# A change to a kernel

A Trainium2 kernel in raw Bass. Each change is traced through the code before it is run; then its result is given, and at the end why.

## The inputs

The reference program's inputs, by name, type and shape:

~~~text
x: float32 [64, 128, 128]
ctx_768: float32 [64, 77, 96]
L0_xattn_w_q: float32 [128, 1024]
L0_xattn_w_kv: float32 [96, 2048]
L0_xattn_w_out: float32 [1024, 128]
L0_xattn_b_out: float32 [128]
L0_ffn_router_w: float32 [8, 128]
L0_ffn_w1: float32 [8, 176, 128]
L0_ffn_w2: float32 [8, 128, 176]
L0_ffn_w3: float32 [8, 176, 128]
L0_ffn_sw1: float32 [176, 128]
L0_ffn_sw2: float32 [128, 176]
L0_ffn_sw3: float32 [176, 128]
~~~

## The kernel

This version passes the check below. Parts that the changes do not touch are left out, as marked.

~~~python
import numpy as np
import concourse.bass as bass
from concourse import mybir
from contextlib import ExitStack
NB, NQ, D = 64, 128, 128
NK, DC = 77, 96
H, DH = 16, 64
E, I, TOPK = 8, 176, 2
GB = 4
NG = NB // GB
HK = H * NK
KR = 96
FU = (E + 1) * I
FC = -(-FU // 128)
FP = FC * 128
FL = FU - (FC - 1) * 128
SP = [(0, 6), (6, 12), (12, 16)]
CP = [(0, GB), (GB, 34), (34, NB)]
OP = [(0, 6), (6, 11), (11, 16)]
GR = 16
EPS = 1e-5
VBOOST = 128.0
TINY = 2.0 ** -60
BIG = 3.0e38
def program(nc, x_d, ctx_d, wq_d, wk_d, wv_d, wo_d, bo_d, rw_d, w1_d, w3_d, w2_d, sel_d,
            ident_d, rank_d, out_d):
    F, R, HF, BF, U = (mybir.dt.float32, mybir.dt.float32r, mybir.dt.float16, mybir.dt.bfloat16,
                       mybir.dt.uint32)
    ACT, ALU, AX = mybir.ActivationFunctionType, mybir.AluOpType, mybir.AxisListType
    ds = bass.ds
    stack = ExitStack()
    with stack:
        def sb(name, shape, dt=F):
            return stack.enter_context(nc.sbuf_tensor(name, shape, dt))
        def bank(name):
            return stack.enter_context(nc.psum_tensor(name, [128, 512], F))
        def sem(name):
            return stack.enter_context(nc.semaphore(name))
        X = sb("X", [128, NB, D])
        ctx_rows = sb("ctx_raw", [128, NB * NK])
# ... lines 41 to 51 left out
        P = sb("P", [128, 2, HK])
        v_hi = sb("v_hi", [KR, 2, H, DH + 1], HF)
        v_lo = sb("v_lo", [KR, 2, H, DH + 1], HF)
        O = sb("O", [128, 2, H * DH])
        OT = sb("OT", [128, 2, 8, NQ])
# ... lines 57 to 62 left out
        ve = sb("ve", [128, 1])
        rstd = sb("rstd", [128, 2])
        half = sb("half", [128, 4])
        ident = sb("ident", [128, 128])
        w1_hi = sb("w1_hi", [128, FP], R)
        w1_lo = sb("w1_lo", [128, FP], R)
        w3_hi = sb("w3_hi", [128, FP - 128], R)
        w3_lo = sb("w3_lo", [128, FP - 128], R)
        rw = sb("rw", [128, E])
        rw_hi = sb("rw_hi", [128, E], R)
        rw_lo = sb("rw_lo", [128, E], R)
        sel = sb("sel", [128, FP], BF)
        amax = sb("amax", [128, 4])
        amall = sb("amall", [128, 4])
        sc = sb("sc", [128, 8])
        rank = sb("rank", [128, GB, E])
        gT = sb("gT", [128, 2 * GB * NQ], BF)
        NT = GB * NQ
        LAG = 3
        HS, HP = 3, LAG
        with ExitStack() as phase_a:
            def early(name, shape, dt=F):
                return phase_a.enter_context(nc.sbuf_tensor(name, shape, dt))
            G = early("G", [128, 2 * GB, H, NK])
# ... lines 87 to 98 left out
        P_flat = P[:, :, :].rearrange("p a n -> p (a n)")
        wv_raw, wo_raw = P_flat[0:DC, 0:H * DH], P_flat[:, H * DH:2 * H * DH]
        w1_raw = pt_hi[:, :, :].rearrange("p a n -> p (a n)").bitcast(F)
        w3_raw = pt_lo[:, :, :].rearrange("p a n -> p (a n)").bitcast(F)
        G_flat = G[:, :, :, :].rearrange("p b h k -> p (b h k)")
        w2_raw = hid[:, :, :].rearrange("p c n -> p (c n)")[:, 0:FP]
        x2T_hi, x2T_lo = a_hi, a_lo
        x2 = ctx_rows[:, 0:NT].rearrange("p (b n) -> p b n", b=GB)
        gate_rows = ctx_rows[:, NT:2 * NT].rearrange("p (b n) -> p b n", b=GB)
        lgT = ctx_rows[0:E, 2 * NT:3 * NT]
        small = ctx_rows[:, 3 * NT:4 * NT]
        y_T = OT[:, 1, :, :].rearrange("p c n -> p (c n)")[:, 0:NT]
        SB = [bank(f"S{p}") for p in range(3)]
        QB = [bank(f"Q{p}") for p in range(2)]
        WB = [bank(f"W{p}") for p in range(3)]
        names = ("ld_x0 ld_x1 ld_x2 ld_ctx0 ld_ctx1 ld_ctx2 ld_qk0 ld_qk1 ld_wv ld_wo ld_w1 ld_w3 ld_rw ld_id ld_sel ld_w2 ld_bo "
                 "ld_rank st_out amax_zero amax_done amax_all scale_step wv_lo_done wo_done a_mm a_hi_done a_lo_done wv_hi_done "
                 "w1_hi_done w3_hi_done w2_hi_done w2_lo_done rw_hi_done w_lo_done half_set ones_set pt_zero "
                 "s_S s_V s_G s_O s_PT s_T s_out s_xT "
                 "a_G a_Vhi a_exp a_PThi a_T a_xT a_cg a_cv "
                 "d_max d_sub d_Vlo d_rec d_On d_PTlo d_res d_bn d_aggr d_xln d_cg d_cv p_ve p_rstd p_xb "
                 "b_x2T b_lgT b_lg b_gT b_a b_b b_g b_y b_yt "
                 "c_x2hi c_lgT c_gT c_silu c_hid c_yT r_hid v_x2lo v_bn v_aggr v_x2 v_gate v_step v_gated v_hid v_out q_rstd q_ve gt_zero").split()
        s = {n: sem(n) for n in names}
        FIRST, LOOP0, LOOP1, LAST = -GB, GB, NB - 2 * GB, NB + 1
        HEAD = NB - GB
        def on(t, lo, hi):
            return not isinstance(t, int) or lo <= t < hi
        def at_slot(t, *which):
            return isinstance(t, int) and t in which
        def wait(eng, name, value):
            if not isinstance(value, int) or value > 0:
                eng.wait_ge(s[name], value)
        def apart(eng):
            eng.nop(nofuse=True)
        def buffer(c, n):
            return c % n if c < FC - 1 else n
        def past(g, c, n):
            return FC * g + (0 if c == FC - 1 else c - n + (c >= n))
        def slots(eng, slot):
            for t in range(FIRST, LOOP0):
                slot(t, t % GB)
            with eng.Fori(1, LOOP1 // GB) as g:
                for j in range(GB):
                    slot(g * GB + j, j)
            for t in range(LOOP1, LAST + 1):
                slot(t, t % GB)
        def q_bank(j, c):
            return (5 * j + (0, 1, 3, 4)[c]) % 2
        def misc(g):
            return WB[0] if isinstance(g, int) and g == 0 else QB[1]
        def up_banks(c):
            if c in (0, FC - 1):
                return SB[(2, 0)[c > 0]], SB[0]
            return (SB[0], SB[2]) if c % 2 == 0 else (SB[1], QB[0])
        def x_bank(j):
            return (5 * j + 2) % 2
        block = stack.enter_context(nc.Block())
        @block.sync
        def _(sp):
# ... lines 159 to 167 left out
            sp.dma_start(X[:, 0:GB, :], x_d[:, 0:GB, :]).then_inc(s["ld_x0"], 16)
            sp.dma_start(ident[:, :], ident_d).then_inc(s["ld_id"], 16)
            sp.dma_start(bo[:, :], bo_d).then_inc(s["ld_bo"], 16)
            sp.dma_start(rw[:, :], rw_d).then_inc(s["ld_rw"], 16)
            sp.dma_start(wo_raw, wo_d).then_inc(s["ld_wo"], 16)
            sp.dma_start(X[:, GB:2 * GB, :], x_d[:, GB:2 * GB, :]).then_inc(s["ld_x1"], 16)
            sp.dma_start(X[:, 2 * GB:, :], x_d[:, 2 * GB:, :]).then_inc(s["ld_x2"], 16)
            sp.dma_start(rank[:, :, :], rank_d).then_inc(s["ld_rank"], 16)
            sp.wait_ge(s["s_S"], 3 * HEAD)
            sp.dma_start(w2_raw, w2_d).then_inc(s["ld_w2"], 16)
            with sp.Fori(0, NG) as g:
                sp.wait_ge(s["v_out"], g + 1)
                sp.dma_start(out_d[:, ds(g * GB, GB), :], X[:, ds(g * GB, GB), :]).then_inc(s["st_out"], 16)
            sp.wait_ge(s["st_out"], 16 * NG)
        @block.gpsimd
        def _(pool):
            pool.dma_start(sel[:, :], sel_d).then_inc(s["ld_sel"], 16)
            pool.memset(half[:, :], -0.5).then_inc(s["half_set"], 1)
            pool.memset(amax[:, :], 0.0).then_inc(s["amax_zero"], 1)
            pool.memset(v_lo[:, :, :, :], 0.0).then_inc(s["ones_set"], 1)
            pool.memset(v_hi[:, :, :, :], 1.0).then_inc(s["ones_set"], 1)
            pool.wait_ge(s["amax_done"], 4)
            nc.gpsimd.partition_all_reduce(amall[:, :], amax[:, :], 128, bass.bass_isa.ReduceOp.max).then_inc(s["amax_all"], 1)
            pool.wait_ge(s["half_set"], 1)
            def spread(g):
                pool.wait_ge(s["v_aggr"], g + 1)
                apart(pool)
                pool.tensor_scalar(small[:, 12:12 + GB], small[:, 1:2 * GB:2], EPS, 1.0, ALU.add, ALU.mult).then_inc(s["q_ve"], 1)
                pool.wait_ge(s["q_ve"], g + 1)
                pool.tensor_tensor(small[:, 8:8 + GB], small[:, 12:12 + GB], half[:, :], ALU.pow).then_inc(s["q_rstd"], 1)
            def slot(t, j):
                if on(t, -2, NB - 2):
                    wait(pool, "d_aggr", t + 3)
                    apart(pool)
                    pool.tensor_scalar(ve[:, 0:1], mv[:, j % 2, 1:2], EPS, 1.0, ALU.add, ALU.mult).then_inc(s["p_ve"], 1)
                    pool.wait_ge(s["p_ve"], t + 3)
                    pool.tensor_tensor(rstd[:, j % 2:j % 2 + 1], ve[:, 0:1], half[:, 0:1], ALU.pow).then_inc(s["p_rstd"], 1)
                if at_slot(t, FIRST + 3):
                    pool.wait_ge(s["w_lo_done"], 2)
                    pool.wait_ge(s["p_rstd"], 2)
                    pool.memset(w1_raw[64:KR, :], 0.0).then_inc(s["pt_zero"], 1)
                    pool.memset(w3_raw[64:KR, :], 0.0).then_inc(s["pt_zero"], 1)
                    pool.wait_ge(s["pt_zero"], 2)
                if on(t, 1, NB + 1):
                    if isinstance(t, int):
                        pool.wait_ge(s[("ld_x0", "ld_x1", "ld_x2")[min((t - 1) // GB, 2)]], 16)
                    if at_slot(t, 1):
                        pool.wait_ge(s["ld_bo"], 16)
                    if at_slot(t, LOOP0 - 1):
                        pool.wait_ge(s["ld_x2"], 16)
                    wait(pool, "d_res", t - 2)
                    k = (j + 1) % 2
                    pool.tensor_tensor(xb[:, k:k + 1, :], X[:, ds(t - 1, 1), :], bo[:, :].rearrange("p (a n) -> p a n", a=1),
                                       ALU.add).then_inc(s["p_xb"], 1)
                if at_slot(t, HEAD):
                    spread(0)
            slots(pool, slot)
            def group(g, more):
                for c in range(FC):
                    pool.wait_ge(s["c_hid"], FC * g + c + 1)
                    k = buffer(c, HP)
                    pool.tensor_tensor(hid_lo[:, k, :], hid[:, buffer(c, HS), :], hid_hi[:, k, :].bitcast(F),
                                       ALU.subtract).then_inc(s["r_hid"], 1)
                    if more and c == 0:
                        spread(g + 1)
            group(0, True)
            with pool.Fori(1, NG - 1) as g:
                group(g, True)
            group(NG - 1, False)
        @block.scalar
        def _(act):
            for q in range(4):
                act.wait_ge(s["a_mm"], q + 1)
                act.activation(a_hi[0:DC, q * 512:(q + 1) * 512], [*SB, QB[0]][q][0:DC, :], ACT.Copy,
                               scale=DH ** -0.5).then_inc(s["a_hi_done"], 1)
            def x2_high(g):
                act.wait_ge(s["b_x2T"], g + 1)
                wait(act, "b_a", FC * (g - 1))
                apart(act)
                act.activation(x2T_hi[:, ds(g % 2 * NT, NT)], misc(g)[:, :], ACT.Copy).then_inc(s["c_x2hi"], 1)
            def logits_out(g):
                act.wait_ge(s["b_lgT"], g + 1)
                act.activation(lgT, misc(g)[0:E, :], ACT.Copy).then_inc(s["c_lgT"], 1)
            def gates_out(g):
                act.wait_ge(s["b_gT"], g + 1)
                apart(act)
                act.activation(gT[:, ds(g % 2 * NT, NT)], misc(g)[:, :], ACT.Copy).then_inc(s["c_gT"], 1)
            def slot(t, j):
                def context_high(t):
                    if isinstance(t, int):
                        act.wait_ge(s["ld_ctx0" if t == FIRST else "ld_ctx1"], 16)
                        if t == 0:
                            act.wait_ge(s["ld_ctx2"], 16)
                    wait(act, "s_G", 4 * (t + 4))
                    apart(act)
                    act.activation(cg_hi[:, :], ctx_raw[:, ds((t + 4) * NK, GB * NK)], ACT.Copy).then_inc(s["a_cg"], 1)
                if at_slot(t, FIRST):
                    context_high(t)
                if on(t, -1, NB - 1):
                    wait(act, "s_V", 2 * t)
                    apart(act)
                    act.activation(cv_hi[:, (j + 1) % 2, :], ctx_raw[:, ds((t + 1) * NK, NK)], ACT.Copy).then_inc(s["a_cv"], 1)
                def v_high(k):
                    wait(act, "s_V", 2 * t + k + 1)
                    if k == 0:
                        wait(act, "s_O", 3 * (t - 1))
                    act.activation(v_hi[0:NK, j % 2, 8 * k:8 * k + 8, 0:DH],
                                   WB[k][0:NK, :].rearrange("p (h n) -> p h n", h=8), ACT.Copy).then_inc(s["a_Vhi"], 1)
                def exps(p):
                    lo, hi = SP[p]
                    wait(act, "d_sub", 3 * t + p + 1)
                    act.activation(P[:, j % 2, lo * NK:hi * NK], P[:, j % 2, lo * NK:hi * NK], ACT.Exp).then_inc(s["a_exp"], 1)
                def g_out(k):
                    wait(act, "s_G", 4 * (t + 4) + k + 1)
                    if k == 0 and j == 0:
                        wait(act, "s_S", 3 * t)
                    half_ = (t // GB + 1) % 2 if isinstance(t, int) else ((t + 4) // GB) % 2
                    apart(act)
                    act.activation(G[:, ds(half_ * GB, GB), 4 * j + k, :],
                                   WB[(2, 0, 1, 0)[k]][:, 0:GB * NK].rearrange("p (b n) -> p b n", b=GB),
                                   ACT.Copy).then_inc(s["a_G"], 1)
                def pt_high(c):
                    wait(act, "s_PT", 4 * t + c + 1)
                    if c == 0:
                        wait(act, "s_O", 3 * (t - 1))
                        if at_slot(t, 0, 1):
                            act.wait_ge(s["pt_zero"], 2)
                    act.activation(pt_hi[0:NK, j % 2, c * 512:(c + 1) * 512], QB[q_bank(j, c)][0:NK, :],
                                   ACT.Copy).then_inc(s["a_PThi"], 1)
                def oT(k):
                    wait(act, "s_T", 2 * (t - 1) + k + 1)
                    wait(act, "s_out", t - 2)
                    act.activation(OT[:, (j + 1) % 2, 4 * k:4 * k + 4, :],
                                   WB[1 + k][:, :].rearrange("p (c n) -> p c n", c=4), ACT.Copy).then_inc(s["a_T"], 1)
                now, gon, old = on(t, 0, NB), on(t, FIRST, NB - GB), on(t, 1, NB + 1)
                if now:
# ... lines 304 to 316 left out
                if on(t, -1, NB - 1):
                    wait(act, "s_xT", t + 2)
                    wait(act, "s_S", 3 * t)
                    act.activation(xT[:, (j + 1) % 2, :], QB[x_bank(j)][:, 0:NQ], ACT.Copy).then_inc(s["a_xT"], 1)
                if gon:
                    g_out(3)
                if on(t + 1, FIRST, NB - GB) and j == GB - 1:
                    context_high(t + 1)
                if now:
                    pt_high(2); pt_high(3)
                if old:
                    oT(0); oT(1)
                if at_slot(t, HEAD + 2):
                    x2_high(0)
                if at_slot(t, HEAD + 3):
                    logits_out(0)
                if at_slot(t, HEAD + 4):
                    act.wait_ge(s["ld_w2"], 16)
                    act.wait_ge(s["s_S"], 3 * NB)
                    act.activation(w2_hi[:, :], w2_raw, ACT.Copy).then_inc(s["w2_hi_done"], 1)
                if at_slot(t, FIRST, FIRST + 1):
                    w, hi, raw = (("w1", w1_hi, w1_raw), ("w3", w3_hi, w3_raw))[t - FIRST]
                    act.wait_ge(s["ld_" + w], 16)
                    act.activation(hi[:, :], raw[:, 0:hi.shape[1]], ACT.Copy).then_inc(s[w + "_hi_done"], 1)
                if at_slot(t, FIRST + 1):
                    act.wait_ge(s["ld_rw"], 16)
                    act.activation(rw_hi[:, :], rw[:, :], ACT.Copy).then_inc(s["rw_hi_done"], 1)
                if at_slot(t, FIRST + 2):
                    act.wait_ge(s["scale_step"], 7)
                    act.wait_ge(s["ld_wv"], 16)
                    act.activation(wv_hi[:, :], wv_raw, ACT.Copy, scale=sc[0:DC, 4:5]).then_inc(s["wv_hi_done"], 1)
                    act.wait_ge(s["ld_wo"], 16)
                    act.activation(wo[:, :, :], wo_raw.rearrange("p (c n) -> p c n", c=8), ACT.Copy,
                                   scale=sc[:, 5:6]).then_inc(s["wo_done"], 1)
            slots(act, slot)
            def chunk(g, c):
                wait(act, "v_gated", FC * g + max(c - 1, 0))
                act.wait_ge(s["b_a"], FC * g + c + 1)
                act.activation(silu[:, c % 2, :], up_banks(c)[0][:, :], ACT.Silu).then_inc(s["c_silu"], 1)
            def hid_high(g, c):
                wait(act, "b_y", past(g, c, HP))
                act.wait_ge(s["v_hid"], FC * g + c + 1)
                act.activation(hid_hi[:, buffer(c, HP), :], hid[:, buffer(c, HS), :], ACT.Copy).then_inc(s["c_hid"], 1)
            def result_out(g):
                act.wait_ge(s["b_y"], FC * (g + 1))
                act.activation(y_T, WB[2][:, :], ACT.Copy).then_inc(s["c_yT"], 1)
            def group(g, more):
                for c in range(FC):
                    if c == LAG and (not isinstance(g, int) or g > 0):
                        result_out(g - 1)
                    chunk(g, c)
                    if more and c == 12:
                        gates_out(g + 1)
                    if c > 0:
                        hid_high(g, c - 1)
                    elif not isinstance(g, int) or g > 0:
                        hid_high(g - 1, FC - 1)
                    if more and c == 4:
                        x2_high(g + 1)
                    if more and c == 5:
                        logits_out(g + 1)
            gates_out(0)
            group(0, True)
            with act.Fori(1, NG - 1) as g:
                group(g, True)
            group(NG - 1, False)
            hid_high(NG - 1, FC - 1)
            result_out(NG - 1)
        @block.vector
        def _(dve):
            for q in range(4):
                dve.wait_ge(s["a_hi_done"], q + 1)
                dve.scalar_tensor_tensor(a_lo[0:DC, q * 512:(q + 1) * 512], [*SB, QB[0]][q][0:DC, :], DH ** -0.5,
                                         a_hi[0:DC, q * 512:(q + 1) * 512].bitcast(F), ALU.mult,
                                         ALU.subtract).then_inc(s["a_lo_done"], 1)
            def scales():
                dve.wait_ge(s["amax_zero"], 1)
                for k, (name, of) in enumerate((("ctx0", 0), ("wv", 3), ("ctx1", 1), ("ctx2", 2))):
                    dve.wait_ge(s["ld_" + name], 16)
                    data = wv_raw if of == 3 else ctx_raw[:, CP[of][0] * NK:CP[of][1] * NK]
                    dve.tensor_reduce(amax[0:DC, of:of + 1], data, AX.X, ALU.max,
                                      apply_absolute_value=True).then_inc(s["amax_done"], 1)
                dve.wait_ge(s["amax_all"], 1)
                dve.tensor_reduce(sc[:, 0:1], amall[:, 0:3], AX.X, ALU.max).then_inc(s["scale_step"], 1)
# ... lines 401 to 412 left out
            def step(ins, g):
                ins.then_inc(s["v_step"], 1)
                steps.append(1)
                dve.wait_ge(s["v_step"], g * STEPS + len(steps))
            STEPS = 15
            def moments(g):
                for i in range(GB):
                    dve.bn_stats(small[:, 16 + 6 * i:22 + 6 * i],
                                 X[:, ds(g * GB + i, 1), :].rearrange("p a n -> p (a n)")).then_inc(s["v_bn"], 1)
                dve.wait_ge(s["v_bn"], GB * (g + 1))
                apart(dve)
                for i in range(GB):
                    last = dve.bn_aggr(small[:, 2 * i:2 * i + 2], small[:, 16 + 6 * i:22 + 6 * i])
                last.then_inc(s["v_aggr"], 1)
            def norm(g):
                wait(dve, "b_x2T", g)
                dve.wait_ge(s["v_aggr"], g + 1)
                dve.wait_ge(s["q_rstd"], g + 1)
                for i in range(GB):
                    last = dve.tensor_scalar(x2[:, i:i + 1, :], X[:, ds(g * GB + i, 1), :], small[:, 2 * i:2 * i + 1],
                                             small[:, 8 + i:9 + i], ALU.subtract, ALU.mult)
                last.then_inc(s["v_x2"], 1)
            def x2_low(g):
                dve.wait_ge(s["c_x2hi"], g + 1)
                dve.tensor_tensor(x2T_lo[:, ds(g % 2 * NT, NT)], misc(g)[:, :], x2T_hi[:, ds(g % 2 * NT, NT)].bitcast(F),
                                  ALU.subtract).then_inc(s["v_x2lo"], 1)
            at = [64 + 32 * i for i in range(8)]
            tile = lambda n: small[:, at[n]:at[n] + GB * E].rearrange("p (b e) -> p b e", e=E)
            lg, eq, pick, pick2, rest, part = (tile(n) for n in range(6))
            bf, bf2 = (small[:, at[n]:at[n] + GB * E // 2].bitcast(BF).rearrange("p (b e) -> p b e", e=E) for n in (6, 7))
            best, best_rank = small[:, 48:48 + GB], small[:, 52:52 + GB]
            hi, mid, lo = (gate_rows[:, :, GR * n:GR * n + E] for n in range(3))
            def wide(tiles):
                return tiles.unsqueeze(2).broadcast_to([128, GB, E])
            def ties(of, g):
                step(dve.tensor_reduce(best, of, AX.X, ALU.max), g)
                step(dve.tensor_tensor(eq, of, wide(best), ALU.is_equal), g)
            def first(into, g):
                step(dve.tensor_tensor(eq, eq, rank[:, :, :], ALU.mult), g)
                step(dve.tensor_reduce(best_rank, eq, AX.X, ALU.max), g)
                step(dve.tensor_tensor(into, eq, wide(best_rank), ALU.is_equal), g)
            PARTS = 6
            def gates(g, part_):
                if part_ == 0:
                    steps.clear()
                    dve.wait_ge(s["b_lg"], g + 1)
                    step(dve.tensor_copy(lg, misc(g)[:, 0:GB * E].rearrange("p (b e) -> p b e", e=E)), g)
                    ties(lg, g)
# ... lines 461 to 476 left out
                    dve.tensor_tensor(part, pick, bf, ALU.subtract).then_inc(s["v_gate"], 1)
                    dve.tensor_copy(hi, bf).then_inc(s["v_gate"], 1)
                    dve.wait_ge(s["v_gate"], 5 * g + 2)
                    dve.tensor_copy(bf2, part).then_inc(s["v_gate"], 1)
                    dve.wait_ge(s["v_gate"], 5 * g + 3)
                    dve.tensor_tensor(lo, part, bf2, ALU.subtract).then_inc(s["v_gate"], 1)
                    dve.tensor_copy(mid, bf2).then_inc(s["v_gate"], 1)
            def slot(t, j):
                def context_low(t):
                    wait(dve, "a_cg", (t + 8) // GB)
                    dve.tensor_tensor(cg_lo[:, :], ctx_raw[:, ds((t + 4) * NK, GB * NK)], cg_hi[:, :].bitcast(F),
                                      ALU.subtract).then_inc(s["d_cg"], 1)
                if at_slot(t, FIRST):
                    context_low(t)
                def piece_max(p):
                    lo, hi = SP[p]
                    wait(dve, "s_S", 3 * t + p + 1)
                    dve.tensor_reduce(top[:, j % 2, lo:hi], SB[p][:, 0:(hi - lo) * NK].rearrange("p (h k) -> p h k", k=NK),
                                      AX.X, ALU.max).then_inc(s["d_max"], 1)
                def piece_sub(p):
                    lo, hi = SP[p]
                    wait(dve, "d_max", 3 * t + p + 1)
                    if p == 0:
                        wait(dve, "s_PT", 4 * (t - 1))
                        if at_slot(t, 0, 1):
                            dve.wait_ge(s["wv_lo_done"], 1)
                            dve.wait_ge(s["wo_done"], 1)
                    dve.tensor_tensor(P[:, j % 2, lo * NK:hi * NK].rearrange("p (h k) -> p h k", k=NK),
                                      SB[p][:, 0:(hi - lo) * NK].rearrange("p (h k) -> p h k", k=NK),
                                      top[:, j % 2, lo:hi].unsqueeze(2).broadcast_to([128, hi - lo, NK]),
                                      ALU.subtract).then_inc(s["d_sub"], 1)
                def v_low(k):
                    wait(dve, "a_Vhi", 2 * t + k + 1)
                    dve.tensor_tensor(v_lo[0:NK, j % 2, 8 * k:8 * k + 8, 0:DH],
                                      WB[k][0:NK, :].rearrange("p (h n) -> p h n", h=8),
                                      v_hi[0:NK, j % 2, 8 * k:8 * k + 8, 0:DH], ALU.subtract).then_inc(s["d_Vlo"], 1)
                def piece(p):
                    lo, hi = OP[p]
                    return SB[p][:, 0:(hi - lo) * (DH + 1)].rearrange("p (h n) -> p h n", n=DH + 1)
                def sums(p):
                    lo, hi = OP[p]
                    wait(dve, "s_O", 3 * (t - 1) + p + 1)
                    dve.reciprocal(rec[:, (j + 1) % 2, lo:hi].unsqueeze(2), piece(p)[:, :, DH:DH + 1]).then_inc(s["d_rec"], 1)
                def normed(p):
                    lo, hi = OP[p]
                    wait(dve, "d_rec", 3 * (t - 1) + p + 1)
                    wait(dve, "s_T", 2 * (t - 2))
                    dve.tensor_tensor(O[:, (j + 1) % 2, lo * DH:hi * DH].rearrange("p (h n) -> p h n", n=DH),
                                      piece(p)[:, :, 0:DH],
                                      rec[:, (j + 1) % 2, lo:hi].unsqueeze(2).broadcast_to([128, hi - lo, DH]),
                                      ALU.mult).then_inc(s["d_On"], 1)
                def pt_low(c):
                    wait(dve, "a_PThi", 4 * t + c + 1)
                    dve.tensor_tensor(pt_lo[0:NK, j % 2, c * 512:(c + 1) * 512], QB[q_bank(j, c)][0:NK, :],
                                      pt_hi[0:NK, j % 2, c * 512:(c + 1) * 512], ALU.subtract).then_inc(s["d_PTlo"], 1)
# ... lines 532 to 550 left out
                if on(t, -1, NB - 1):
                    wait(dve, "a_cv", t + 2)
                    dve.tensor_tensor(cv_lo[:, (j + 1) % 2, :], ctx_raw[:, ds((t + 1) * NK, NK)],
                                      cv_hi[:, (j + 1) % 2, :].bitcast(F), ALU.subtract).then_inc(s["d_cv"], 1)
                if on(t, -2, NB - 2):
                    if isinstance(t, int):
                        dve.wait_ge(s[("ld_x0", "ld_x1", "ld_x2")[min((t + 2) // GB, 2)]], 16)
                    if at_slot(t, LOOP0 - 1):
                        dve.wait_ge(s["ld_x2"], 16)
                    dve.bn_stats(bn[:, :], X[:, ds(t + 2, 1), :].rearrange("p a n -> p (a n)")).then_inc(s["d_bn"], 1)
                    dve.wait_ge(s["d_bn"], t + 3)
                    apart(dve)
# ... lines 563 to 565 left out
                if at_slot(t, HEAD):
                    dve.memset(gate_rows[:, :, :], 0.0).then_inc(s["gt_zero"], 1)
                    moments(0)
                    dve.wait_ge(s["gt_zero"], 1)
                    dve.memset(gate_rows[:, :, E:E + 1], 1.0).then_inc(s["gt_zero"], 1)
                if at_slot(t, HEAD + 1):
                    norm(0)
                if on(t, 0, NB):
                    pt_low(2); pt_low(3)
                if at_slot(t, HEAD + 2):
                    x2_low(0)
                if at_slot(t, HEAD + 4):
                    dve.wait_ge(s["ld_rank"], 16)
                    for part_ in range(PARTS - 1):
                        gates(0, part_)
                if at_slot(t, FIRST):
                    scales()
                if at_slot(t, FIRST + 1, FIRST + 2):
                    w, hi, lo, raw = (("w1", w1_hi, w1_lo, w1_raw), ("w3", w3_hi, w3_lo, w3_raw))[t - FIRST - 1]
                    dve.wait_ge(s[w + "_hi_done"], 1)
                    dve.tensor_tensor(lo[:, :], raw[:, 0:hi.shape[1]], hi[:, :].bitcast(F), ALU.subtract).then_inc(s["w_lo_done"], 1)
                if at_slot(t, FIRST + 2):
                    dve.wait_ge(s["rw_hi_done"], 1)
                    dve.tensor_tensor(rw_lo[:, :], rw[:, :], rw_hi[:, :].bitcast(F), ALU.subtract).then_inc(s["w_lo_done"], 1)
                    dve.wait_ge(s["wv_hi_done"], 1)
                    dve.scalar_tensor_tensor(wv_lo[:, :], wv_raw, sc[0:DC, 4:5], wv_hi[:, :].bitcast(F), ALU.mult,
                                             ALU.subtract).then_inc(s["wv_lo_done"], 1)
            slots(dve, slot)
            def chunk(g, c, more):
                wait(dve, "r_hid", past(g, c, HS))
                if c == 0:
                    wait(dve, "v_hid", FC * g)
                dve.wait_ge(s["b_g"], FC * g + c + 1)
                dve.wait_ge(s["c_silu"], FC * g + c + 1)
                dve.tensor_tensor(gated[:, c % 2, :], WB[c % 2][:, :], silu[:, c % 2, :], ALU.mult).then_inc(s["v_gated"], 1)
                if more and c >= FC - 1 - PARTS and c < FC - 1:
                    gates(g + 1, c - (FC - 1 - PARTS))
                if c < FC - 1:
                    dve.wait_ge(s["b_b"], (FC - 1) * g + c + 1)
                dve.wait_ge(s["v_gated"], FC * g + c + 1)
                if c < FC - 1:
                    out, up, gate = hid[:, buffer(c, HS), :], up_banks(c)[1][:, :], gated[:, c % 2, :]
                else:
                    out, up, gate = hid[0:64, HS, :], up_banks(c)[1][64:128, :], gated[0:64, c % 2, :]
                dve.tensor_tensor(out, up, gate, ALU.mult).then_inc(s["v_hid"], 1)
            def group(g, more):
                for c in range(FC):
                    chunk(g, c, more)
                    if more and c == 0:
                        moments(g + 1)
                    if more and c == 2:
                        norm(g + 1)
                    if c == LAG and (not isinstance(g, int) or g > 0):
                        result(g - 1)
                    if more and c == 4:
                        x2_low(g + 1)
            def result(g):
                dve.wait_ge(s["b_yt"], g + 1)
                dve.tensor_tensor(X[:, ds(g * GB, GB), :], QB[1][:, :].rearrange("p (b n) -> p b n", b=GB),
                                  X[:, ds(g * GB, GB), :], ALU.add).then_inc(s["v_out"], 1)
            gates(0, PARTS - 1)
            dve.wait_ge(s["w2_hi_done"], 1)
            dve.wait_ge(s["s_O"], 3 * NB)
            dve.tensor_tensor(w2_lo[:, :], w2_raw, w2_hi[:, :].bitcast(F), ALU.subtract).then_inc(s["w2_lo_done"], 1)
            dve.wait_ge(s["w2_lo_done"], 1)
            dve.memset(hid[64:128, HS, :], 0.0)
            group(0, True)
# ... lines 633 to 637 left out
        def _(pe):
            for q in range(4):
                pe.wait_ge(s["ld_qk0" if q == 0 else "ld_qk1"], 32)
                for i in range(4):
                    h = 4 * q + i
                    last = pe.matmul([*SB, QB[0]][q][0:DC, i * D:(i + 1) * D], wk_raw[:, h * DC:(h + 1) * DC],
                                     wq_raw[:, h * D:(h + 1) * D], start=True, stop=True)
                last.then_inc(s["a_mm"], 1)
            pe.wait_ge(s["a_lo_done"], 4)
            def three(out, w_hi, w_lo, m_hi, m_lo):
                pe.matmul(out, w_hi, m_hi, start=True, stop=False)
                pe.matmul(out, w_hi, m_lo, start=False, stop=False)
                return pe.matmul(out, w_lo, m_hi, start=False, stop=True)
            def x2_turn(g):
                pe.wait_ge(s["v_x2"], g + 1)
                wait(pe, "v_out", g - 1)
                for i in range(GB):
                    last = pe.transpose(misc(g)[:, i * NQ:(i + 1) * NQ], x2[:, i, :], ident[:, :])
                last.then_inc(s["b_x2T"], 1)
            def logits(g):
                pe.wait_ge(s["v_x2lo"], g + 1)
                at = ds(g % 2 * NT, NT)
                three(misc(g)[0:E, :], rw_hi[:, :], rw_lo[:, :], x2T_hi[:, at], x2T_lo[:, at]).then_inc(s["b_lgT"], 1)
            def logits_turn(g):
                pe.wait_ge(s["c_lgT"], g + 1)
                apart(pe)
                for i in range(GB):
                    last = pe.transpose(misc(g)[:, i * E:(i + 1) * E], lgT[:, i * NQ:(i + 1) * NQ], ident[0:E, 0:E])
                last.then_inc(s["b_lg"], 1)
            def gates_turn(g):
                pe.wait_ge(s["v_gate"], 5 * g + 5)
                for i in range(GB):
                    last = pe.transpose(misc(g)[:, i * NQ:(i + 1) * NQ], gate_rows[:, i, :], ident[:, :])
                last.then_inc(s["b_gT"], 1)
            def slot(t, j):
                def scores():
                    wait(pe, "a_xT", t + 1)
                    wait(pe, "a_G", 4 * (t - j) + 16)
                    half_ = (t // GB) % 2 if isinstance(t, int) else (t // GB) % 2
                    for p, (lo, hi) in enumerate(SP):
                        wait(pe, "d_On", 3 * (t - 2) + p + 1)
                        pe.matmul(SB[p][:, 0:(hi - lo) * NK], xT[:, j % 2, :],
                                  G_flat[:, ds((half_ * GB + j) * HK + lo * NK, (hi - lo) * NK)],
                                  start=True, stop=True).then_inc(s["s_S"], 1)
                def values(k):
                    wait(pe, "d_cv", t + 1)
                    if k == 0 and at_slot(t, HEAD + 3):
                        pe.wait_ge(s["v_x2lo"], 1)
                    if k == 0:
                        wait(pe, "a_G", 4 * (t + 4) if on(t, FIRST, NB - GB) else 4 * (NB - GB))
                    else:
                        wait(pe, "a_T", 2 * (t - 2) + 1)
                    if at_slot(t, 0):
                        pe.wait_ge(s["wv_lo_done"], 1)
                        pe.wait_ge(s["a_G"], 16)
                    cols = slice(k * 512, (k + 1) * 512)
                    three(WB[k][0:NK, :], cv_hi[:, j % 2, :], cv_lo[:, j % 2, :], wv_hi[:, cols],
                          wv_lo[:, cols]).then_inc(s["s_V"], 1)
# ... lines 696 to 708 left out
                def pv(p):
# ... lines 710 to 715 left out
                    if p == 0:
                        wait(pe, "d_PTlo", 4 * t)
                        wait(pe, "d_Vlo", 2 * t)
                        if at_slot(t, 1):
                            pe.wait_ge(s["ones_set"], 2)
                    for i, h in enumerate(range(lo, hi)):
                        out = SB[p][:, i * (DH + 1):(i + 1) * (DH + 1)]
# ... lines 723 to 727 left out
                def p_turn(c):
                    wait(pe, "a_exp", 3 * t + (1, 2, 2, 3)[c])
                    if c < 3:
                        wait(pe, "d_PTlo", 4 * t + (-1, 0, 2)[c])
                    elif on(t, -1, NB - 1):
                        wait(pe, "a_xT", t + 2)
                    else:
                        wait(pe, "d_PTlo", 4 * t + 1)
                    for i in range(4):
                        h = 4 * c + i
                        last = pe.transpose(QB[q_bank(j, c)][0:NK, i * NQ:(i + 1) * NQ],
                                            P[:, j % 2, h * NK:(h + 1) * NK], ident[:, :])
                    last.then_inc(s["s_PT"], 1)
                def o_turn(k):
                    wait(pe, "d_On", 3 * (t - 1) + k + 2)
                    if k == 0:
                        if on(t, FIRST, NB - GB):
                            wait(pe, "a_G", 4 * (t + 4) + 3)
                        elif on(t, 0, NB):
                            wait(pe, "d_Vlo", 2 * t + 2)
                        else:
                            wait(pe, "a_T", 2 * (t - 2) + 1)
                    else:
                        wait(pe, "d_res", t - 1)
                    for i in range(4):
                        c = 4 * k + i
                        last = pe.transpose(WB[1 + k][:, i * NQ:(i + 1) * NQ], O[:, (j + 1) % 2, c * 128:(c + 1) * 128], ident[:, :])
                    last.then_inc(s["s_T"], 1)
                def project():
                    wait(pe, "a_T", 2 * (t - 1))
                    if on(t, FIRST, NB - GB):
                        wait(pe, "a_G", 4 * (t + 4) + 1)
                    if at_slot(t, 2):
                        pe.wait_ge(s["wo_done"], 1)
                    for c in range(8):
                        last = pe.matmul(WB[2][:, 0:D], OT[:, j % 2, c, :], wo[:, c, :], start=(c == 0), stop=(c == 7))
                    last.then_inc(s["s_out"], 1)
                now, gon, old = on(t, 0, NB), on(t, FIRST, NB - GB), on(t, 1, NB + 1)
                if now:
# ... lines 767 to 781 left out
                if on(t, -1, NB - 1):
                    wait(pe, "d_xln", t + 2)
                    if at_slot(t, -1):
                        pe.wait_ge(s["ld_id"], 16)
                    wait(pe, "d_PTlo", 4 * t + 1)
                    pe.transpose(QB[x_bank(j)][:, 0:NQ], xln[:, (j + 1) % 2, :], ident[:, :]).then_inc(s["s_xT"], 1)
                if gon:
                    g_piece(3)
                if now:
                    p_turn(2); p_turn(3)
                if old:
                    o_turn(0); o_turn(1)
                if at_slot(t, HEAD + 2, HEAD + 3):
                    pe.wait_ge(s["d_Vlo"], 2 * t + 1)
                    (x2_turn, logits)[t - HEAD - 2](0)
                if at_slot(t, HEAD + 4):
                    logits_turn(0)
            slots(pe, slot)
            def up(g, c):
                at, cols = ds(g % 2 * NT, NT), slice(c * 128, (c + 1) * 128)
                before = FC * g + max(c - 1, 0)
                last = c == FC - 1
                if c in (0, 2):
                    wait(pe, "v_hid", FC * g + c - (2 if c == 0 else 1))
                else:
                    wait(pe, "c_silu", before)
                three(up_banks(c)[0][:, :], w1_hi[:, cols], w1_lo[:, cols], x2T_hi[:, at], x2T_lo[:, at]).then_inc(s["b_a"], 1)
                if c == 0:
                    pe.wait_ge(s["c_gT"], g + 1)
                wait(pe, "v_gated", before)
                pe.matmul(WB[c % 2][:, :], sel[:, cols], gT[:, at], start=True, stop=True).then_inc(s["b_g"], 1)
                if last:
                    return
                wait(pe, "v_hid", before)
                three(up_banks(c)[1][:, :], w3_hi[:, cols], w3_lo[:, cols], x2T_hi[:, at], x2T_lo[:, at]).then_inc(s["b_b"], 1)
            def down(g, c):
                if c == 0:
                    wait(pe, "c_yT", g)
                pe.wait_ge(s["r_hid"], FC * g + c + 1)
                k, cols, first, final = buffer(c, HP), slice(c * 128, (c + 1) * 128), c == 0, c == FC - 1
                pe.matmul(WB[2][:, :], w2_hi[:, cols], hid_hi[:, k, :], start=first, stop=False)
                pe.matmul(WB[2][:, :], w2_hi[:, cols], hid_lo[:, k, :], start=False, stop=False)
                pe.matmul(WB[2][:, :], w2_lo[:, cols], hid_hi[:, k, :], start=False, stop=final).then_inc(s["b_y"], 1)
            def result_turn(g):
                pe.wait_ge(s["c_yT"], g + 1)
                for i in range(GB):
                    last = pe.transpose(QB[1][:, i * NQ:(i + 1) * NQ], y_T[:, i * D:(i + 1) * D], ident[:, :])
                last.then_inc(s["b_yt"], 1)
            def group(g, more):
                for c in range(FC):
                    up(g, c)
                    if more and c == 12:
                        gates_turn(g + 1)
                    if c >= LAG:
                        down(g, c - LAG)
                    elif not isinstance(g, int) or g > 0:
                        down(g - 1, FC - LAG + c)
                    if c == LAG and (not isinstance(g, int) or g > 0):
                        result_turn(g - 1)
                    if more and c == 4:
                        x2_turn(g + 1)
                    if more and c == 5:
                        logits(g + 1)
                    if more and c == 6:
                        logits_turn(g + 1)
            pe.wait_ge(s["w_lo_done"], 3)
            pe.wait_ge(s["ld_sel"], 16)
            pe.wait_ge(s["d_PTlo"], 4 * NB)
            pe.wait_ge(s["a_T"], 2 * NB)
            pe.wait_ge(s["d_On"], 3 * NB)
            pe.wait_ge(s["d_res"], NB)
            gates_turn(0)
            pe.wait_ge(s["w2_lo_done"], 1)
            group(0, True)
            with pe.Fori(1, NG - 1) as g:
# ... lines 857 to 861 left out
def kernel(x, ctx_768, L0_xattn_w_q, L0_xattn_w_kv, L0_xattn_w_out, L0_xattn_b_out, L0_ffn_router_w,
# ... lines 863 to 896 left out
    ins = [nc.dram_tensor(n + "_in", a.shape, mybir.dt.from_np(a.dtype), kind="ExternalInput").ap() for n, a in arrays.items()]
    out = nc.dram_tensor("y_out", (128, NB, D), mybir.dt.float32, kind="ExternalOutput").ap()
# ... lines 899 to 902 left out
~~~

## The check

Each version is built for the chip and then run in the instruction-level simulator with its race detector on. The run must end, and the outputs must be finite and agree with the reference within bounds. A version can fail by a data race, a semaphore race, a deadlock, NaN or inf, wrong values, a read of memory that it has not written, or a refusal by the build. The simulator fills memory that was never written with NaN and refuses most reads of bytes that still belong to an earlier tile.

## Change 1, to the kernel above

~~~diff
--- before.py
+++ after.py
@@ -69,8 +69,6 @@
         w3_hi = sb("w3_hi", [128, FP - 128], R)
         w3_lo = sb("w3_lo", [128, FP - 128], R)
         rw = sb("rw", [128, E])
-        rw_hi = sb("rw_hi", [128, E], R)
-        rw_lo = sb("rw_lo", [128, E], R)
         sel = sb("sel", [128, FP], BF)
         amax = sb("amax", [128, 4])
         amall = sb("amall", [128, 4])
@@ -105,7 +103,7 @@
         x2T_hi, x2T_lo = a_hi, a_lo
         x2 = ctx_rows[:, 0:NT].rearrange("p (b n) -> p b n", b=GB)
         gate_rows = ctx_rows[:, NT:2 * NT].rearrange("p (b n) -> p b n", b=GB)
-        lgT = ctx_rows[0:E, 2 * NT:3 * NT]
+        x2T = ctx_rows[:, 2 * NT:3 * NT]
         small = ctx_rows[:, 3 * NT:4 * NT]
         y_T = OT[:, 1, :, :].rearrange("p c n -> p (c n)")[:, 0:NT]
         SB = [bank(f"S{p}") for p in range(3)]
@@ -113,12 +111,12 @@
         WB = [bank(f"W{p}") for p in range(3)]
         names = ("ld_x0 ld_x1 ld_x2 ld_ctx0 ld_ctx1 ld_ctx2 ld_qk0 ld_qk1 ld_wv ld_wo ld_w1 ld_w3 ld_rw ld_id ld_sel ld_w2 ld_bo "
                  "ld_rank st_out amax_zero amax_done amax_all scale_step wv_lo_done wo_done a_mm a_hi_done a_lo_done wv_hi_done "
-                 "w1_hi_done w3_hi_done w2_hi_done w2_lo_done rw_hi_done w_lo_done half_set ones_set pt_zero "
+                 "w1_hi_done w3_hi_done w2_hi_done w2_lo_done w_lo_done half_set ones_set pt_zero "
                  "s_S s_V s_G s_O s_PT s_T s_out s_xT "
                  "a_G a_Vhi a_exp a_PThi a_T a_xT a_cg a_cv "
                  "d_max d_sub d_Vlo d_rec d_On d_PTlo d_res d_bn d_aggr d_xln d_cg d_cv p_ve p_rstd p_xb "
-                 "b_x2T b_lgT b_lg b_gT b_a b_b b_g b_y b_yt "
-                 "c_x2hi c_lgT c_gT c_silu c_hid c_yT r_hid v_x2lo v_bn v_aggr v_x2 v_gate v_step v_gated v_hid v_out q_rstd q_ve gt_zero").split()
+                 "b_x2T b_lg b_gT b_a b_b b_g b_y b_yt "
+                 "c_x2hi c_x2T c_gT c_silu c_hid c_yT r_hid r_x2lo v_bn v_aggr v_x2 v_gate v_step v_gated v_hid v_out q_rstd q_ve gt_zero").split()
         s = {n: sem(n) for n in names}
         FIRST, LOOP0, LOOP1, LAST = -GB, GB, NB - 2 * GB, NB + 1
         HEAD = NB - GB
@@ -195,6 +193,11 @@
                 pool.tensor_scalar(small[:, 12:12 + GB], small[:, 1:2 * GB:2], EPS, 1.0, ALU.add, ALU.mult).then_inc(s["q_ve"], 1)
                 pool.wait_ge(s["q_ve"], g + 1)
                 pool.tensor_tensor(small[:, 8:8 + GB], small[:, 12:12 + GB], half[:, :], ALU.pow).then_inc(s["q_rstd"], 1)
+            def x2_low(g):
+                pool.wait_ge(s["c_x2hi"], g + 1)
+                apart(pool)
+                pool.tensor_tensor(x2T_lo[:, ds(g % 2 * NT, NT)], x2T, x2T_hi[:, ds(g % 2 * NT, NT)].bitcast(F),
+                                   ALU.subtract).then_inc(s["r_x2lo"], 1)
             def slot(t, j):
                 if on(t, -2, NB - 2):
                     wait(pool, "d_aggr", t + 3)
@@ -221,6 +224,8 @@
                                        ALU.add).then_inc(s["p_xb"], 1)
                 if at_slot(t, HEAD):
                     spread(0)
+                if at_slot(t, HEAD + 3):
+                    x2_low(0)
             slots(pool, slot)
             def group(g, more):
                 for c in range(FC):
@@ -230,6 +235,8 @@
                                        ALU.subtract).then_inc(s["r_hid"], 1)
                     if more and c == 0:
                         spread(g + 1)
+                    if more and c == 5:
+                        x2_low(g + 1)
             group(0, True)
             with pool.Fori(1, NG - 1) as g:
                 group(g, True)
@@ -241,13 +248,14 @@
                 act.activation(a_hi[0:DC, q * 512:(q + 1) * 512], [*SB, QB[0]][q][0:DC, :], ACT.Copy,
                                scale=DH ** -0.5).then_inc(s["a_hi_done"], 1)
             def x2_high(g):
+                wait(act, "b_lg", g)
+                wait(act, "r_x2lo", g)
                 act.wait_ge(s["b_x2T"], g + 1)
+                act.activation(x2T, misc(g)[:, :], ACT.Copy).then_inc(s["c_x2T"], 1)
                 wait(act, "b_a", FC * (g - 1))
+                act.wait_ge(s["c_x2T"], g + 1)
                 apart(act)
-                act.activation(x2T_hi[:, ds(g % 2 * NT, NT)], misc(g)[:, :], ACT.Copy).then_inc(s["c_x2hi"], 1)
-            def logits_out(g):
-                act.wait_ge(s["b_lgT"], g + 1)
-                act.activation(lgT, misc(g)[0:E, :], ACT.Copy).then_inc(s["c_lgT"], 1)
+                act.activation(x2T_hi[:, ds(g % 2 * NT, NT)], x2T, ACT.Copy).then_inc(s["c_x2hi"], 1)
             def gates_out(g):
                 act.wait_ge(s["b_gT"], g + 1)
                 apart(act)
@@ -328,8 +336,6 @@
                     oT(0); oT(1)
                 if at_slot(t, HEAD + 2):
                     x2_high(0)
-                if at_slot(t, HEAD + 3):
-                    logits_out(0)
                 if at_slot(t, HEAD + 4):
                     act.wait_ge(s["ld_w2"], 16)
                     act.wait_ge(s["s_S"], 3 * NB)
@@ -338,9 +344,6 @@
                     w, hi, raw = (("w1", w1_hi, w1_raw), ("w3", w3_hi, w3_raw))[t - FIRST]
                     act.wait_ge(s["ld_" + w], 16)
                     act.activation(hi[:, :], raw[:, 0:hi.shape[1]], ACT.Copy).then_inc(s[w + "_hi_done"], 1)
-                if at_slot(t, FIRST + 1):
-                    act.wait_ge(s["ld_rw"], 16)
-                    act.activation(rw_hi[:, :], rw[:, :], ACT.Copy).then_inc(s["rw_hi_done"], 1)
                 if at_slot(t, FIRST + 2):
                     act.wait_ge(s["scale_step"], 7)
                     act.wait_ge(s["ld_wv"], 16)
@@ -373,8 +376,6 @@
                         hid_high(g - 1, FC - 1)
                     if more and c == 4:
                         x2_high(g + 1)
-                    if more and c == 5:
-                        logits_out(g + 1)
             gates_out(0)
             group(0, True)
             with act.Fori(1, NG - 1) as g:
@@ -432,10 +433,6 @@
                     last = dve.tensor_scalar(x2[:, i:i + 1, :], X[:, ds(g * GB + i, 1), :], small[:, 2 * i:2 * i + 1],
                                              small[:, 8 + i:9 + i], ALU.subtract, ALU.mult)
                 last.then_inc(s["v_x2"], 1)
-            def x2_low(g):
-                dve.wait_ge(s["c_x2hi"], g + 1)
-                dve.tensor_tensor(x2T_lo[:, ds(g % 2 * NT, NT)], misc(g)[:, :], x2T_hi[:, ds(g % 2 * NT, NT)].bitcast(F),
-                                  ALU.subtract).then_inc(s["v_x2lo"], 1)
             at = [64 + 32 * i for i in range(8)]
             tile = lambda n: small[:, at[n]:at[n] + GB * E].rearrange("p (b e) -> p b e", e=E)
             lg, eq, pick, pick2, rest, part = (tile(n) for n in range(6))
@@ -572,8 +569,6 @@
                     norm(0)
                 if on(t, 0, NB):
                     pt_low(2); pt_low(3)
-                if at_slot(t, HEAD + 2):
-                    x2_low(0)
                 if at_slot(t, HEAD + 4):
                     dve.wait_ge(s["ld_rank"], 16)
                     for part_ in range(PARTS - 1):
@@ -585,8 +580,6 @@
                     dve.wait_ge(s[w + "_hi_done"], 1)
                     dve.tensor_tensor(lo[:, :], raw[:, 0:hi.shape[1]], hi[:, :].bitcast(F), ALU.subtract).then_inc(s["w_lo_done"], 1)
                 if at_slot(t, FIRST + 2):
-                    dve.wait_ge(s["rw_hi_done"], 1)
-                    dve.tensor_tensor(rw_lo[:, :], rw[:, :], rw_hi[:, :].bitcast(F), ALU.subtract).then_inc(s["w_lo_done"], 1)
                     dve.wait_ge(s["wv_hi_done"], 1)
                     dve.scalar_tensor_tensor(wv_lo[:, :], wv_raw, sc[0:DC, 4:5], wv_hi[:, :].bitcast(F), ALU.mult,
                                              ALU.subtract).then_inc(s["wv_lo_done"], 1)
@@ -617,8 +610,6 @@
                         norm(g + 1)
                     if c == LAG and (not isinstance(g, int) or g > 0):
                         result(g - 1)
-                    if more and c == 4:
-                        x2_low(g + 1)
             def result(g):
                 dve.wait_ge(s["b_yt"], g + 1)
                 dve.tensor_tensor(X[:, ds(g * GB, GB), :], QB[1][:, :].rearrange("p (b n) -> p b n", b=GB),
@@ -655,14 +646,10 @@
                     last = pe.transpose(misc(g)[:, i * NQ:(i + 1) * NQ], x2[:, i, :], ident[:, :])
                 last.then_inc(s["b_x2T"], 1)
             def logits(g):
-                pe.wait_ge(s["v_x2lo"], g + 1)
-                at = ds(g % 2 * NT, NT)
-                three(misc(g)[0:E, :], rw_hi[:, :], rw_lo[:, :], x2T_hi[:, at], x2T_lo[:, at]).then_inc(s["b_lgT"], 1)
-            def logits_turn(g):
-                pe.wait_ge(s["c_lgT"], g + 1)
-                apart(pe)
+                pe.wait_ge(s["c_x2T"], g + 1)
                 for i in range(GB):
-                    last = pe.transpose(misc(g)[:, i * E:(i + 1) * E], lgT[:, i * NQ:(i + 1) * NQ], ident[0:E, 0:E])
+                    last = pe.matmul(misc(g)[:, i * E:(i + 1) * E], x2T[:, i * NQ:(i + 1) * NQ], rw[:, :],
+                                     start=True, stop=True)
                 last.then_inc(s["b_lg"], 1)
             def gates_turn(g):
                 pe.wait_ge(s["v_gate"], 5 * g + 5)
@@ -682,7 +669,7 @@
                 def values(k):
                     wait(pe, "d_cv", t + 1)
                     if k == 0 and at_slot(t, HEAD + 3):
-                        pe.wait_ge(s["v_x2lo"], 1)
+                        pe.wait_ge(s["c_x2T"], 1)
                     if k == 0:
                         wait(pe, "a_G", 4 * (t + 4) if on(t, FIRST, NB - GB) else 4 * (NB - GB))
                     else:
@@ -791,15 +778,17 @@
                     p_turn(2); p_turn(3)
                 if old:
                     o_turn(0); o_turn(1)
+                if at_slot(t, HEAD + 3):
+                    pe.wait_ge(s["ld_rw"], 16)
                 if at_slot(t, HEAD + 2, HEAD + 3):
                     pe.wait_ge(s["d_Vlo"], 2 * t + 1)
                     (x2_turn, logits)[t - HEAD - 2](0)
-                if at_slot(t, HEAD + 4):
-                    logits_turn(0)
             slots(pe, slot)
             def up(g, c):
                 at, cols = ds(g % 2 * NT, NT), slice(c * 128, (c + 1) * 128)
                 before = FC * g + max(c - 1, 0)
+                if c == 0:
+                    wait(pe, "r_x2lo", g + 1)
                 last = c == FC - 1
                 if c in (0, 2):
                     wait(pe, "v_hid", FC * g + c - (2 if c == 0 else 1))
@@ -842,9 +831,7 @@
                         x2_turn(g + 1)
                     if more and c == 5:
                         logits(g + 1)
-                    if more and c == 6:
-                        logits_turn(g + 1)
-            pe.wait_ge(s["w_lo_done"], 3)
+            pe.wait_ge(s["w_lo_done"], 2)
             pe.wait_ge(s["ld_sel"], 16)
             pe.wait_ge(s["d_PTlo"], 4 * NB)
             pe.wait_ge(s["a_T"], 2 * NB)
~~~

### Trace

**Step 1. Hunks in order.**
- Allocations `rw_hi` and `rw_lo` go.
- `lgT`, 8 partitions of `ctx_rows[:, 1024:1536]`, becomes `x2T`, all 128 partitions of the same columns.
- Semaphores: `rw_hi_done`, `b_lgT`, `c_lgT` and `v_x2lo` go; `c_x2T` and `r_x2lo` come.
- Pool gains `x2_low`, called at slot HEAD+3 = 63 and at c == 5 of each group with `more`.
- ACT `x2_high` copies `misc(g)` to `x2T`, then `x2T` to `x2T_hi`. `logits_out` and the rw rounding go.
- DVE loses `x2_low` with its calls, and the `rw_lo` subtraction.
- PE `logits` becomes four matmuls of `x2T` against `rw` that raise `b_lg`. `logits_turn` goes.
- PE waits: `values` at slot 63 takes `c_x2T`; `ld_rw` is waited at slot 63; `up(g, 0)` waits `r_x2lo`; `w_lo_done` drops from 3 to 2.

**Step 2. Shapes and arithmetic.** `x2_turn` puts x2 of block i, transposed, into `misc(g)[:, i*128:(i+1)*128]`, features on partitions. The new product uses a 128×128 stationary block and `rw` [128, 8], giving [128 tokens, 8] in columns 8i to 8i+7. `gates` reads `misc(g)[:, 0:GB * E]` as (b e), the same layout the removed transposes made. Both operands are fp32; `scores` already multiplies by `G_flat`, a view of the default-F tensor `G`. Each matmul has `start=True, stop=True`. The Trainium skill says such a start clears written-bits over the bank but not data; nothing accumulates here, so the earlier columns stand.

**Step 3. Are the `x2T` bytes free?** At 77 columns a block, columns 1024 to 1535 hold context blocks 13 to 19. Their single-block reads occur by slot t = 18, grouped reads earlier. The first x2T write is on ACT at slot 62. DVE reads of these blocks raise `d_cv`, PE `values` waits on it, and ACT `v_high` waits on `s_V`, so DVE's reads precede the write. The neighbours do not overlap: x2 0–511, gate rows 512–1023, small 1536–2047. The extra partitions 8–127 are in `ctx_rows`, declared with 128; other uses of those partitions in the left-out definitions are not visible.

**Step 4. `x2_high`, group 0.** `wait` skips `b_lg` at 0, `r_x2lo` at 0 and `b_a` at −13 (FC = 13). `b_x2T >= 1` orders the bank read after the transposes. The first activation raises `c_x2T` to 1; `act.wait_ge(s["c_x2T"], g + 1)` then stands before the second activation reads x2T. That same-engine read after write is closed by a semaphore, not by queue order.

**Step 5. Reuse of `x2T`.** Its readers in group g are ACT's second copy, Pool's subtraction and PE's matmuls. Overwriting for group 1 waits `b_lg >= 1` and `r_x2lo >= 1`. `b_lg` is on the last of four matmuls, which the Trainium skill states complete in program order. `r_x2lo` follows `c_x2hi`, covering ACT's own read. For group 7 both waits are 7, and for group 15 both are 15. No later increment can stand in, since each group's next one follows this overwrite.

**Step 6. Pool operands and hi/lo reuse.** Pool now reads only SBUF (`x2T`, `x2T_hi`), so its lack of a PSUM port does not matter. Its form, fp32 minus a bitcast hi, matches `hid_lo`. `c_x2hi >= g+1` implies x2T was complete. For writing `x2T_lo` half g%2, the old reader is `up(g-2, ·)`; ACT waited `b_a >= 13(g-1)`, and the last `b_a` follows every `b_b` of that group in PE order, so Pool inherits it. At g = 0 the old a_lo reads by PE precede `x2_turn(0)` in PE order, and `b_x2T` leads to Pool through ACT.

**Step 7. Does PE use `x2T_lo` early?** It formerly learned of it through `v_x2lo` before the logits. Now `wait(pe, "r_x2lo", g + 1)` sits in `up` at c == 0, before the first `three`. Values are 1, 8 and 16 for groups 0, 7 and 15. Chunks 1 to 12 follow on the same engine. It also implies `c_x2hi >= g+1`, which covers `x2T_hi`.

**Step 8. Bank `WB[0]` in slots 62 to 64.** `x2_turn(0)` writes after `d_Vlo >= 125`. ACT copies it out. `values(0)` at slot 63 rewrites the bank after `c_x2T >= 1`; DVE no longer reads it for the low part, so that wait covers its only reader. At slot 63 the logits wait `d_Vlo >= 127`, after v_low(0), itself after v_high(0). Logits now remain there until `gates` at slot 64. Does anything overwrite them? Slot 64 has `now` false, so no `values`, and `o_turn` uses WB[1] and WB[2]; `g_out` ended at slot 59. `gates_turn(0)` waits `v_gate >= 5`. The inner bodies of `g_piece` and the left-out slot lines are not visible, but the printed guards exclude new writers.

**Step 9. Bank `QB[1]` for g ≥ 1.** PE at c == 3 writes the result transposes, DVE reads them and raises `v_out`. At c == 4 `x2_turn(g+1)` waits `v_out >= g`, which covers results through group g−1. ACT's copy raises `c_x2T`; the logits at c == 5 wait for it. DVE reads the logits at c == 6 (FC−1−PARTS = 6), waiting `b_lg >= g+2`. `up_banks` uses QB[0], never QB[1]. The next writer is `gates_turn` at c == 12, after `v_gate`. No overlap.

**Step 10. Deadlock.** Slot route: Pool spread at 60, DVE norm at 61, PE transposes and ACT copies at 62, Pool x2_low at 63. Pool's `p_xb` for slot 63 is issued before it blocks, and nothing in that route needs its slot-64 work. Group route: x2_high follows chunk 4 on ACT and needs PE's c == 4 transposes, which need DVE's norm after c == 2 and the result at c == 3. Pool at c == 5 first does r_hid, then finds `c_x2hi` due from ACT's c == 4, already before the c_hid it just met (given at ACT's c == 6). `up(g+1, 0)` comes later. For group 1, `b_lg` and `r_x2lo` of 1 come from slot 63. No cycle.

**Step 11. Removed blocks.** `w_lo_done` now has two increments, w1_lo and w3_lo, matching PE's 2 and Pool's 2. `rw` has its own `ld_rw >= 16` at slot 63 before the first logits. DVE's lost `c_x2hi` wait: later DVE work has direct waits (`b_lg`, `b_g`, `b_x2T`). gate_rows reuse is ordered by chunk's `b_g`, after `gates_turn` on PE. The removed `apart(pe)` went with its transposes; the new single-wait form resembles `result_turn`, which has none. ACT's first copy has three waits without `apart`, and `scores` has three too; what `apart` exists for is not printed.

**Step 12. Weighing.** No fault follows from the printed lines. The riskiest access is the single-buffered x2T overwrite, closed by `wait(act, "b_lg", g)` with `wait(act, "r_x2lo", g)`; the next is `up` reading x2T_lo, closed by its `r_x2lo` wait. Residual doubt lies in left-out lines and in the bare waits. The forecast is a pass.

Verdict before the run: it passes the check (chance of passing: 87 in 100).

### Result

The version passed the check.

## Why change 1 passed

A near version failed with a data race:

~~~text
PsumBankConflict: PSUM bank conflict (core 0): DVE READ(W0) and the earlier Activation READ(W0) both use PSUM bank 5, partitions 0-31, and nothing orders them: the earlier instruction is Activation instruction #1101 and engine DVE is only synchronized with Activation instructions through #1100.
Prior Instruction I-1442 : ACT Activation out=[dt.float32@ctx_raw_set+1024:[[4928, 128], [1, 512]]] in=[dt.float32@W0_set:[[512, 128], [1, 512]], 0, 1, 0] func=ActivationFunctionType.Copy  update:S[c_x2T]++1
[cut]
~~~

From that version to this one (the hunks that bear on the fault; 6 others are left out):

~~~diff
--- before.py
+++ after.py
@@ -194,4 +194,9 @@
                 pool.wait_ge(s["q_ve"], g + 1)
                 pool.tensor_tensor(small[:, 8:8 + GB], small[:, 12:12 + GB], half[:, :], ALU.pow).then_inc(s["q_rstd"], 1)
+            def x2_low(g):
+                pool.wait_ge(s["c_x2hi"], g + 1)
+                apart(pool)
+                pool.tensor_tensor(x2T_lo[:, ds(g % 2 * NT, NT)], x2T, x2T_hi[:, ds(g % 2 * NT, NT)].bitcast(F),
+                                   ALU.subtract).then_inc(s["r_x2lo"], 1)
             def slot(t, j):
                 if on(t, -2, NB - 2):
@@ -220,4 +225,6 @@
                 if at_slot(t, HEAD):
                     spread(0)
+                if at_slot(t, HEAD + 3):
+                    x2_low(0)
             slots(pool, slot)
             def group(g, more):
@@ -240,10 +249,12 @@
                                scale=DH ** -0.5).then_inc(s["a_hi_done"], 1)
             def x2_high(g):
+                wait(act, "b_lg", g)
+                wait(act, "r_x2lo", g)
                 act.wait_ge(s["b_x2T"], g + 1)
+                act.activation(x2T, misc(g)[:, :], ACT.Copy).then_inc(s["c_x2T"], 1)
                 wait(act, "b_a", FC * (g - 1))
+                act.wait_ge(s["c_x2T"], g + 1)
                 apart(act)
-                act.activation(x2T_hi[:, ds(g % 2 * NT, NT)], misc(g)[:, :], ACT.Copy).then_inc(s["c_x2hi"], 1)
-                wait(act, "b_lg", g)
-                act.activation(x2T, misc(g)[:, :], ACT.Copy).then_inc(s["c_x2T"], 1)
+                act.activation(x2T_hi[:, ds(g % 2 * NT, NT)], x2T, ACT.Copy).then_inc(s["c_x2hi"], 1)
             def gates_out(g):
                 act.wait_ge(s["b_gT"], g + 1)
@@ -423,8 +434,4 @@
                                              small[:, 8 + i:9 + i], ALU.subtract, ALU.mult)
                 last.then_inc(s["v_x2"], 1)
-            def x2_low(g):
-                dve.wait_ge(s["c_x2hi"], g + 1)
-                dve.tensor_tensor(x2T_lo[:, ds(g % 2 * NT, NT)], misc(g)[:, :], x2T_hi[:, ds(g % 2 * NT, NT)].bitcast(F),
-                                  ALU.subtract).then_inc(s["v_x2lo"], 1)
             at = [64 + 32 * i for i in range(8)]
             tile = lambda n: small[:, at[n]:at[n] + GB * E].rearrange("p (b e) -> p b e", e=E)
@@ -563,6 +570,4 @@
                 if on(t, 0, NB):
                     pt_low(2); pt_low(3)
-                if at_slot(t, HEAD + 2):
-                    x2_low(0)
                 if at_slot(t, HEAD + 4):
                     dve.wait_ge(s["ld_rank"], 16)
~~~

The easiest place to break is the bank that `misc(g)` names. After `x2_turn(g)`, both halves of the split and the logits need the same transposed data.

In the near version ACT read the bank twice: once for `x2T_hi`, raising `c_x2hi`, and again for `x2T`, raising `c_x2T`. DVE `x2_low` waited only `c_x2hi`, then read `misc(g)` itself. Nothing ordered ACT's second read with DVE's read. The message names that pair on W0: the ACT copy with `update:S[c_x2T]++1` is instruction #1101, and DVE is synchronized only through #1100, likely the `x2T_hi` copy.

Two reads count. The Trainium skill says two engines on one bank and quadrant collide, ACT reads against DVE reads included, and the message applies the same rule.

Here one read of the bank remains for this split: `act.activation(x2T, misc(g)[:, :], ACT.Copy)`. The high half reads `x2T` after `act.wait_ge(s["c_x2T"], g + 1)`, and the low half runs on Pool from SBUF after `c_x2hi`. PE's next write of the bank waits `c_x2T`, in `values` at slot 63 or in `logits`, which therefore covers that reader. The single `x2T` is kept until `b_lg` and `r_x2lo` reach g, and PE reads `x2T_lo` only after `wait(pe, "r_x2lo", g + 1)`.

The trace in hindsight. The forecast was right. Step 8 decided it: "DVE no longer reads it for the low part, so that wait covers its only reader". Step 6 supports it, since Pool reads only SBUF. The final ranking put the `x2T` overwrite first, though the near run shows that the shared bank read was a real risk. Step 3 rested partly on the left-out definitions around `ctx_rows`, and step 8 on the inner bodies of `g_piece` and left-out slot lines. The pass settles those doubts, and the bare waits without `apart` in step 11, for the simulator's check only; a chip run is not run.

To carry over. To carry over, as a rule: when a change adds a second PSUM read of a bank and quadrant that another engine also reads, check that each pair of reads by the two engines is ordered, either because the other engine waits for the last of those reads or because the added read waits for the other engine's, because reads against reads collide too; copying once to SBUF and feeding every other reader from there removes the pair.
